# A change to a kernel

A Trainium2 kernel in raw Bass for eight cores. Each change is traced through the code before it is run; then its result is given, and at the end why.

## The reference

~~~python
import numpy as np
import jax
import jax.numpy as jnp
def _softmax(x, axis=-1):
    return jax.nn.softmax(x, axis=axis)
def _gelu(x):
    return jax.nn.gelu(x, approximate=True)
def _silu(x):
    return jax.nn.silu(x)
def _sigmoid(x):
    return jax.nn.sigmoid(x)
def _layernorm(x, axis=-1, eps=1e-5):
    m = jnp.mean(x, axis=axis, keepdims=True)
    v = jnp.var(x, axis=axis, keepdims=True)
    return (x - m) / jnp.sqrt(v + eps)
def _scatter_add(tgt, idx, src, axis=0):
    return tgt.at[idx].add(src)
def _segment_sum(src, seg, n):
    return jax.ops.segment_sum(src, seg, n)
kernel_name = 'mk_sandwich_d1_jaxref_1024_98165c'
def setup_inputs(seed: int = 0):
    np.random.seed(seed)
    _w = jnp.asarray
    def _L0_attn_setup():
        import jax, jax.numpy as jnp
        import numpy as np
        DIM = 1024
        STATE_DIM = 256
        SEL_HIDDEN = 512
        BATCH = 4
        SEQ = 4096
        key = jax.random.key(seed)
        ks = jax.random.split(key, 6)
        x = jax.random.normal(ks[0], (BATCH, SEQ, DIM), dtype=jnp.float32)
        W_in = jax.random.normal(ks[1], (STATE_DIM, DIM), dtype=jnp.float32) / np.sqrt(DIM)
        W_sel_in = jax.random.normal(ks[2], (SEL_HIDDEN, DIM), dtype=jnp.float32) / np.sqrt(DIM)
        W_sel_out = jax.random.normal(ks[3], (4 * STATE_DIM, SEL_HIDDEN), dtype=jnp.float32) / np.sqrt(SEL_HIDDEN)
        W_out = jax.random.normal(ks[4], (DIM, STATE_DIM), dtype=jnp.float32) / np.sqrt(STATE_DIM)
        d_param = jnp.ones((STATE_DIM,), dtype=jnp.float32)
        return {'x': x, 'W_in': W_in, 'W_sel_in': W_sel_in, 'W_sel_out': W_sel_out, 'W_out': W_out, 'd_param': d_param}
    _L0_attn_in = _L0_attn_setup()
    def _L0_ffn_setup():
        import jax, jax.numpy as jnp
        import numpy as np
        B, S, D_MODEL, D_HIDDEN = (4, 2048, 1024, 4096)
        def act_quant(x):
            scale = 127.0 / jnp.clip(jnp.max(jnp.abs(x), axis=-1, keepdims=True), 1e-05)
            return jnp.clip(jnp.round(x * scale), -128, 127) / scale
        def weight_quant(w):
            scale = 1.0 / jnp.clip(jnp.mean(jnp.abs(w)), 1e-05)
            return jnp.clip(jnp.round(w * scale), -1, 1) / scale
        def bit_linear(x, w):
            xq = x + jax.lax.stop_gradient(act_quant(x) - x)
            wq = w + jax.lax.stop_gradient(weight_quant(w) - w)
            return jnp.einsum('bsd,hd->bsh', xq, wq)
        def depthwise_conv1d(x_bcl, w, b):
            y = jax.lax.conv_general_dilated(x_bcl, w, window_strides=(1,), padding=[(1, 1)], dimension_numbers=('NCH', 'OIH', 'NCH'), feature_group_count=x_bcl.shape[1])
            return y + b[None, :, None]
        key = jax.random.key(seed)
        ks = jax.random.split(key, 5)
        lim1 = 1.0 / np.sqrt(D_MODEL)
        lim2 = 1.0 / np.sqrt(D_HIDDEN)
        limc = 1.0 / np.sqrt(3.0)
        return {'x': jax.random.normal(ks[0], (B, S, D_MODEL), dtype=jnp.float32), 'w1': jax.random.uniform(ks[1], (D_HIDDEN, D_MODEL), jnp.float32, -lim1, lim1), 'conv_w': jax.random.uniform(ks[2], (D_HIDDEN, 1, 3), jnp.float32, -limc, limc), 'conv_b': jax.random.uniform(ks[3], (D_HIDDEN,), jnp.float32, -limc, limc), 'w2': jax.random.uniform(ks[4], (D_MODEL, D_HIDDEN), jnp.float32, -lim2, lim2)}
    _L0_ffn_in = _L0_ffn_setup()
    _d = {
        "L0_attn_x": _L0_attn_in["x"],
        "L0_attn_W_in": _L0_attn_in["W_in"],
        "L0_attn_W_sel_in": _L0_attn_in["W_sel_in"],
        "L0_attn_W_sel_out": _L0_attn_in["W_sel_out"],
        "L0_attn_W_out": _L0_attn_in["W_out"],
        "L0_attn_d_param": _L0_attn_in["d_param"],
        "L0_ffn_w1": _L0_ffn_in["w1"],
        "L0_ffn_conv_w": _L0_ffn_in["conv_w"],
        "L0_ffn_conv_b": _L0_ffn_in["conv_b"],
        "L0_ffn_w2": _L0_ffn_in["w2"],
    }
    _x0 = _d["L0_attn_x"]
    _d["L0_attn_x"] = jax.random.normal(jax.random.fold_in(jax.random.key(seed), 1), (8, 4096, 1024), dtype=_x0.dtype)
    del _x0
    return _d
def reference(L0_attn_x, L0_attn_W_in, L0_attn_W_sel_in, L0_attn_W_sel_out, L0_attn_W_out, L0_attn_d_param, L0_ffn_w1, L0_ffn_conv_w, L0_ffn_conv_b, L0_ffn_w2):
    def _L0_attn_ref(x, W_in, W_sel_in, W_sel_out, W_out, d_param):
        import jax, jax.numpy as jnp
        import numpy as np
        DIM = 1024
        STATE_DIM = 256
        SEL_HIDDEN = 512
        BATCH = 4
        SEQ = 4096
        u = jnp.einsum('btd,nd->btn', x, W_in)
        sel_h = jax.nn.silu(jnp.einsum('btd,hd->bth', x, W_sel_in))
        gates = jnp.einsum('bth,gh->btg', sel_h, W_sel_out)
        a_raw, b_raw, c_raw, d_raw = jnp.split(gates, 4, axis=-1)
        a = jax.nn.sigmoid(a_raw)
        b = jnp.tanh(b_raw)
        c = jnp.tanh(c_raw)
        dg = jax.nn.sigmoid(d_raw)
        bu = b * u
        aT = jnp.swapaxes(a, 0, 1)
        buT = jnp.swapaxes(bu, 0, 1)
        h0 = jnp.zeros((x.shape[0], W_in.shape[0]), dtype=x.dtype)
        def step(h_prev, ab):
            a_t, bu_t = ab
            h_t = a_t * h_prev + bu_t
            return (h_t, h_t)
        _, hT = jax.lax.scan(step, h0, (aT, buT))
        h = jnp.swapaxes(hT, 0, 1)
        y = c * h + d_param[None, None, :] * dg * u
        return jnp.einsum('btn,dn->btd', y, W_out)
    def _L0_ffn_ref(x, w1, conv_w, conv_b, w2):
        import jax, jax.numpy as jnp
        import numpy as np
        B, S, D_MODEL, D_HIDDEN = (4, 2048, 1024, 4096)
        def act_quant(x):
            scale = 127.0 / jnp.clip(jnp.max(jnp.abs(x), axis=-1, keepdims=True), 1e-05)
            return jnp.clip(jnp.round(x * scale), -128, 127) / scale
        def weight_quant(w):
            scale = 1.0 / jnp.clip(jnp.mean(jnp.abs(w)), 1e-05)
            return jnp.clip(jnp.round(w * scale), -1, 1) / scale
        def bit_linear(x, w):
            xq = x + jax.lax.stop_gradient(act_quant(x) - x)
            wq = w + jax.lax.stop_gradient(weight_quant(w) - w)
            return jnp.einsum('bsd,hd->bsh', xq, wq)
        def depthwise_conv1d(x_bcl, w, b):
            y = jax.lax.conv_general_dilated(x_bcl, w, window_strides=(1,), padding=[(1, 1)], dimension_numbers=('NCH', 'OIH', 'NCH'), feature_group_count=x_bcl.shape[1])
            return y + b[None, :, None]
        h = bit_linear(x, w1)
        h = depthwise_conv1d(h.transpose(0, 2, 1), conv_w, conv_b)
        h = h.transpose(0, 2, 1)
        h = jax.nn.silu(h)
        return bit_linear(h, w2)
    x = L0_attn_x
    x = x + _layernorm(_L0_attn_ref(_layernorm(x, axis=-1), L0_attn_W_in, L0_attn_W_sel_in, L0_attn_W_sel_out, L0_attn_W_out, L0_attn_d_param), axis=-1)
    x = x + _layernorm(_L0_ffn_ref(_layernorm(x, axis=-1), L0_ffn_w1, L0_ffn_conv_w, L0_ffn_conv_b, L0_ffn_w2), axis=-1)
    return x
~~~

## The kernel

This version passes the check below. Parts that the changes do not touch are left out, as marked.

~~~python
import numpy as np
import concourse.bass as bass
import concourse.mybir as mybir
from contextlib import ExitStack
from concourse.bass_utils import run_bass_kernel_spmd
from concourse.alu_op_type import AluOpType as OP
F32 = mybir.dt.float32
BF16 = mybir.dt.bfloat16
F8 = mybir.dt.float8e4
AF = mybir.ActivationFunctionType
AX = mybir.AxisListType.X
D = 1024
T_TOK = 4096
HD = 4096
# ... lines 15 to 17 left out
RC = 12582912.0
NG = 32
NB = 16
NF = 8
NXS = 11
NH4 = 72
LAG = 6
class Q:
# ... lines 26 to 37 left out
    def wait(self, en, *toks):
        for s, v in self.fresh(en, toks):
            self.q[en].append(lambda e, S, s=s, v=v: e.wait_ge(S[s], v))
    def op(self, en, f, *toks, inc=True, attach=True):
        need = self.fresh(en, toks)
        on = need.pop() if need and attach and en != "t" else None
        for s, v in need:
            self.q[en].append(lambda e, S, s=s, v=v: e.wait_ge(S[s], v))
        sem = self.OWN[en] if inc else None
        if inc:
            self.cnt[sem] = self.cnt.get(sem, 0) + 1
# ... lines 49 to 54 left out
        self.q[en].append(emit)
        return (sem, self.cnt[sem]) if inc else None
    def dma(self, en, out, in_, sem, *toks):
        self.wait(en, *toks, (sem, self.cnt.get(sem, 0)))
        self.cnt[sem] = self.cnt.get(sem, 0) + 16
        self.q[en].append(lambda e, S: e.dma_start(out=out, in_=in_).then_inc(S[sem], 16))
        return (sem, self.cnt[sem])
    def all(self):
        return list(self.cnt.items())
def build_program():
# ... lines 65 to 70 left out
    w1T_h = nc.dram_tensor("w1T", [128, 8 * HD], F32, kind="ExternalInput").ap()
    w2T_h = nc.dram_tensor("w2T", [128, 32 * D], F32, kind="ExternalInput").ap()
    dp_h = nc.dram_tensor("dp", [128, 2], F32, kind="ExternalInput").ap()
    cw_h = nc.dram_tensor("cw", [128, 96], F32, kind="ExternalInput").ap()
# ... lines 75 to 81 left out
    def sb(name, cols, dt):
        at = place[0]
        place[0] = at + (cols * size[dt] + 31) // 32 * 32
        return nc.alloc_sbuf_tensor_at(name, [128, cols], dt, offset=at)
    w1q = sb("w1q", 8 * HD, F8)
    w2q_at = place[0]
    w2q = sb("w2q", 32 * D, F8)
    identf = sb("identf", 128, F32)
    identb = sb("identb", 128, BF16)
    ones = sb("ones", 128, F32)
    dp2 = sb("dp2", 2, F32)
    cwt = sb("cwt", 96, F32)
# ... lines 94 to 104 stand in the diff
    wsoT = sb("wsoT_b", 4 * D, BF16)
    woutT = sb("woutT_b", 2 * D, BF16)
    xinT = [sb("xinT%d" % k, 8 * 256, BF16) for k in range(2)]
    place[0] = both_end + 32 * 1024
    kw = [sb("kw%d" % k, D, F32) for k in range(2)]
    stgC = [sb("stgC%d" % k, D, F32) for k in range(4)]
# ... lines 111 to 113 left out
    selh = sb("selh", 4 * 256, BF16)
    u_sb = [sb("u_sb%d" % k, 512, BF16) for k in range(2)]
    ad = sb("ad", 1024, F32)
    bcg = sb("bcg", 1024, BF16)
    bu = sb("bu", 512, F32)
# ... lines 119 to 125 stand in the diff
    place[0] = w2q_at
    stg = [sb("stg%d" % k, D, F32) for k in range(8)]
    assert place[0] <= w2q_at + 32 * D
    place[0] = both_end
    h4 = sb("h4", NH4 * 512, BF16)
    xqT = [xqT0, sb("xqT1", 4096, BF16)]
# ... lines 132 to 136 left out
    amax = sb("amax", 512, BF16)
    bc2 = [sb("bc2_%d" % k, 512, BF16) for k in range(2)]
    x2q = [sb("x2q%d" % k, D, F32) for k in range(2)]
    kqB = sb("kqB", D, F32)
    xqmB = sb("xqmB", D, BF16)
# ... lines 142 to 149 stand in the diff
    assert max(a_end, b_end) <= nc.sbuf_usable_end, (a_end, b_end, nc.sbuf_usable_end)
    ps = lambda name, cols: st_.enter_context(nc.psum_tensor(name, [128, cols], F32))
    with st_:
        pF = ps("pF", 2048)
        pO = ps("pO", 1024)
        pT0 = ps("pT0", 512)
        pT1 = ps("pT1", 512)
        pT0b = pT0.ap().bitcast(BF16).rearrange("p (k t) -> p k t", k=8)
        pT1b = pT1.ap().bitcast(BF16).rearrange("p (k t) -> p k t", k=8)
# ... lines 159 to 161 left out
        rcc = consts[:, 0:1]
        nrc = consts[:, 3:4]
        one1 = ones[:, 0:1]
# ... lines 165 to 172 left out
        V = lambda f, *t, **kw_: q.op("v", f, *t, **kw_)
        A = lambda f, *t, **kw_: q.op("a", f, *t, **kw_)
        G = lambda f, *t, **kw_: q.op("g", f, *t, **kw_)
        P = lambda f, *t, **kw_: q.op("t", f, *t, **kw_)
        G(lambda e: e.memset(consts[:, 0:1], RC))
        G(lambda e: e.memset(consts[:, 1:2], -0.5))
        g_nrc = G(lambda e: e.memset(consts[:, 3:4], -RC))
        t = G(lambda e: e.memset(ones[:, :], 1.0))
        G(lambda e: e.memset(nmean[:, 0:1], 0.0))
        g_nm0 = G(lambda e: e.memset(nmean[:, NG + 1:NG + 2], 0.0))
        g_idf = G(lambda e: e.affine_select(
# ... lines 184 to 189 stand in the diff
        d_wso = q.dma("g", wsoT[:, :], wsoT_h[:, :], "wa2")
        d_small = [q.dma("sy", dp2[:, :], dp_h[:, :], "sm0"),
                   q.dma("sy", cwt[:, :], cw_h[:, :], "sm1"),
                   q.dma("sy", cbt[:, :], cb_h[:, :], "sm2")]
        v_dp2 = V(lambda e: e.tensor_scalar_mul(dp2[:, :], dp2[:, :], 0.5), d_small[0])
        Z = lambda n=NG + 2: [None] * n
        x_ld, v_st1, g_nm, g_r1, g_c, a_xn, p_t1, v_t1 = (Z(), Z(), Z(), Z(), Z(), Z(), Z(),
                                                                Z())
        p_u, p_sel, a_u, a_selh, p_bc, p_ad, a_bc, a_ad = (Z(), Z(), Z(), Z(), Z(), Z(), Z(), Z())
# ... lines 199 to 205 stand in the diff
        def load_x(gi):
            if gi >= NG:
                return
            old = gi - NXS
            x_ld[gi] = q.dma("sy", slot(gi)[:, 0:D], x_h[128 * gi:128 * (gi + 1), :],
                             "xl%d" % (gi % NXS),
                             *((a_k[old], d_x2[old], v_mx[old], a_sq[old]) if old >= 0 else ()))
        def cols(name, k, n):
            for j in range(n):
                sc(name, n * k + j)
            at = col[(name, n * k)]
            return sm[:, at:at + n]
        def ln1_stats(gi):
            X, k = slot(gi), gi % 2
            both = cols("bn1", k, 12)
            old = v_st1[gi - 2] if gi >= 2 else None
            V(lambda e: e.bn_stats(both[:, 0:6], X[:, 0:512]), x_ld[gi], old)
            t = V(lambda e: e.bn_stats(both[:, 6:12], X[:, 512:1024]))
            v_st1[gi] = V(lambda e: e.bn_aggr(X[:, D:D + 2], both), t)
        def ln1_chain(gi):
            X, r1, ee, nm = slot(gi), sc("r1", gi % 2), sc("e1", gi % 2), nmean[:, gi + 1:gi + 2]
            t = G(lambda e: e.tensor_scalar(ee, X[:, D + 1:D + 2], EPS, None, OP.add), v_st1[gi])
            g_nm[gi] = G(lambda e: e.tensor_scalar(nm, X[:, D:D + 1], -1.0, None, OP.mult))
            g_r1[gi] = G(lambda e: e.tensor_tensor(r1, ee, nhalf, OP.pow), t)
        def ln1_center(gi):
            X, nm = slot(gi), nmean[:, gi + 1:gi + 2]
            g_c[gi] = G(lambda e: e.tensor_scalar(X[:, 0:D], X[:, 0:D], nm, one1, OP.add, OP.mult), g_nm[gi])
        def ln1_xn(gi):
            a_xn[gi] = A(lambda e: e.activation(
# ... lines 235 to 241 stand in the diff
                    inc=(k == 7))
# ... lines 243 to 257 stand in the diff
            q.wait("t", d_wsel, a_bc[b - 1] if b else None)
            for m in range(4):
                for k in range(8):
                    p_sel[b] = P(lambda e, m=m, k=k: e.matmul(
                        pF[:, 256 * m:256 * (m + 1)],
                        wselT[:, 512 * k + 128 * m:512 * k + 128 * (m + 1)],
# ... lines 264 to 271 stand in the diff
        def gates_mm(b):
            def quad(at, order):
                for gi_, m in enumerate(order):
                    for k in range(4):
                        t = P(lambda e, gi_=gi_, m=m, k=k: e.matmul(
                            pF[:, at + 256 * gi_:at + 256 * (gi_ + 1)],
                            wsoT[:, 1024 * k + 128 * m:1024 * k + 128 * (m + 1)],
                            selh[:, 256 * k:256 * (k + 1)], start=(k == 0), stop=(k == 3)),
                            inc=(gi_ == 3 and k == 3))
# ... lines 281 to 287 stand in the diff
                        v_ch[b - 1] if b else None, p_bc[b])
        def ad_ev(b):
            a_ad[b] = A(lambda e: e.activation(ad[:, :], pF[:, 1024:2048], AF.Tanh, scale=0.5),
                        v_y[b - 1] if b else None, p_ad[b])
        def recur(b):
            par = b % 2
            u, h, ho, y = u_sb[par], hsc[par], hsc[1 - par], ysb[par]
            t_a = V(lambda e: e.tensor_scalar(ad[:, 0:512], ad[:, 0:512], 0.5, 0.5, OP.mult, OP.add),
                    a_ad[b], v_y[b - 1] if b else None)
            v_bu[b] = V(lambda e: e.tensor_tensor(bu[:, :], bcg[:, 0:512], u[:, :], OP.mult),
                        a_bc[b], a_u[b])
            v_du[b] = V(lambda e: e.scalar_tensor_tensor(
                ad[:, 512:1024], ad[:, 512:1024], 1.0, u[:, :], OP.add, OP.mult), a_u[b])
            for n in range(2):
                init = 0.0 if b == 0 else ho[:, 256 * n + 255:256 * n + 256]
                t = V(lambda e, n=n, init=init: e.tensor_tensor_scan(
                    h[:, 256 * n:256 * (n + 1)], ad[:, 256 * n:256 * (n + 1)],
                    bu[:, 256 * n:256 * (n + 1)], init, OP.mult, OP.add), t_a, v_bu[b])
            v_ch[b] = V(lambda e: e.tensor_tensor(ch[:, :], bcg[:, 512:1024], h[:, :], OP.mult), t)
            for n in range(2):
                v_y[b] = V(lambda e, n=n: e.scalar_tensor_tensor(
                    y[:, 256 * n:256 * (n + 1)], ad[:, 512 + 256 * n:512 + 256 * (n + 1)],
                    dp2[:, n:n + 1], ch[:, 256 * n:256 * (n + 1)], OP.mult, OP.add),
                    v_dp2, p_o[2 * b - 3] if b >= 2 else None, v_ch[b], v_du[b])
        def out_mm(gi):
            b, s = gi // 2, gi % 2
            y = ysb[b % 2]
            q.wait("t", a_wout, v_y[b], v_x2[gi - 1] if gi else None)
            for n in range(2):
                for jj in range(2):
                    p_o[gi] = P(lambda e, n=n, jj=jj: e.matmul(
# ... lines 319 to 321 left out
                        start=(n == 0), stop=(n == 1)), inc=(n == 1 and jj == 1))
# ... lines 323 to 328 left out
        def out_chain(gi):
            mv, r2, ee = cols("m2", gi % 2, 2), sc("r2", gi % 2), sc("e2", gi % 2)
            t = G(lambda e: e.tensor_scalar(ee, mv[:, 1:2], EPS, None, OP.add), v_st2[gi])
            g_r2[gi] = G(lambda e: e.tensor_tensor(r2, ee, nhalf, OP.pow), t)
        def out_res(gi):
            X = slot(gi)
            v_x2[gi] = V(lambda e: e.scalar_tensor_tensor(
                X[:, 0:D], pO[:, :], sc("r2", gi % 2), X[:, 0:D], OP.mult, OP.add),
                g_r2[gi], a_xn[gi])
# ... lines 338 to 341 left out
        def ln3_max(gi, src):
            v_mx[gi] = V(lambda e: e.tensor_reduce(sc("mx", gi % 2), src[:, 0:D], AX, OP.max,
                                                   apply_absolute_value=True),
                         v_x2[gi], xq_ld[gi])
        def ln3_sq(gi, src, jk):
            a_junk[0] = a_sq[gi] = A(lambda e: e.activation(
                jk[:, :], src[:, 0:D], AF.Square, accum_out=sc("ssq", gi % 2)),
                a_junk[0], v_x2[gi], xq_ld[gi], attach=False)
        def ln3_chain(gi):
            k = gi % 2
            e3, r3, ssq = sc("e3", k), sc("r3", k), sc("ssq", k)
            t = G(lambda e: e.tensor_scalar(e3, ssq, 1.0 / D, EPS, OP.mult, OP.add), a_sq[gi])
            g_r3[gi] = G(lambda e: e.tensor_tensor(r3, e3, nhalf, OP.pow), t)
        def ln3_fin(gi):
            k = gi % 2
            mx, r3, mab, inv, a1, g1 = [sc(n, k) for n in ("mx", "r3", "mab", "inv", "a1", "g1")]
            t = V(lambda e: e.tensor_scalar(mab, mx, r3, 1e-5, OP.mult, OP.max),
                  v_mx[gi], g_r3[gi])
            t2 = V(lambda e: e.reciprocal(inv, mab), t)
            V(lambda e: e.tensor_scalar(g1, mab, 1.0 / 127.0, None, OP.mult))
            v_a1[gi] = V(lambda e: e.tensor_scalar(a1, r3, inv, 127.0, OP.mult, OP.mult), t2)
        def quant_k(gi, src, kq):
            a_k[gi] = A(lambda e: e.activation(kq[:, :], src[:, 0:D], AF.Identity,
                                               bias=rcc, scale=sc("a1", gi % 2)),
                        v_xq[gi - 1] if gi else None, v_a1[gi])
        def quant_x(gi, kq, xqm):
# ... lines 368 to 388 stand in the diff
            while n_issued[0] < min(upto, len(order)):
                k = n_issued[0]
                h, p = order[k]
# ... lines 392 to 415 stand in the diff
                                                   apply_absolute_value=True), *toks)
            a_junk[0] = A(lambda e: e.activation(junk[:, :], S_[:, :], AF.Abs, accum_out=c),
# ... lines 418 to 446 stand in the diff
            c = sc("wom", n)
            t = V(lambda e, n=n, c=c: e.reduce_sum(c, wo_f[n][:, :], AX), d_wo)
            t = V(lambda e, c=c: e.tensor_scalar(c, c, -1.0 / D, None, OP.mult), t)
            a_wout = A(lambda e, n=n, c=c: e.activation(
                woutT[:, D * n:D * (n + 1)], wo_f[n][:, :], AF.Identity, bias=c), t)
        q.wait("a", g_nrc, a_wout)
        work = weight_work()
# ... lines 454 to 456 left out
        grp = lambda n: n if 0 <= n < NG else None
        for H in range(NG + 7):
            gT, go, gs, gk, gq = (grp(H - d) for d in (1, 6, 7, 8, 9))
            gs, gk, gq = (g if g is not None and g < 4 else None for g in (gs, gk, gq))
# ... lines 461 to 466 stand in the diff
            if gs is not None:
                ln3_sq(gs, slot(gs), junk)
                ln3_max(gs, slot(gs))
            if go is not None:
                out_mm(go)
            if gT is not None:
                ln1_T(gT)
            if H < NG:
                ln1_stats(H)
                ln1_chain(H)
            if go is not None:
                out_stats(go)
                out_chain(go)
            if H < NG:
                ln1_center(H)
# ... lines 482 to 506 stand in the diff
                out_res(go)
            if H < 8:
                next(work, None)
            if bu_ is not None:
# ... lines 511 to 520 stand in the diff
        g_re, g_sv = Z(NW // 4), Z(NW // 4)
        v_q, p_w2 = Z(NW), Z(NW)
        v_bc2, v_amax, v_g2 = Z(NF + 1), Z(NF + 1), Z(NF + 1)
        x2_ld, d_out = Z(NG + 2), Z(NG + 2)
# ... lines 525 to 539 stand in the diff
        def load_x2q(gi):
            if gi < NG:
                xq_ld[gi] = q.dma("sy", x2q[gi % 2][:, :], x2_h[128 * gi:128 * (gi + 1), :],
                                  "xq%d" % (gi % 2), a_k[gi - 2])
        def w1_mm(n):
            f, c = n // 32, n % 32
            xT = xqT[f % 2].ap().rearrange("p (g k t) -> p g k t", g=4, k=8)
            q.wait("t", a_t2[4 * f + 3], a_ev[n - 2] if n >= 2 else None)
            for k in range(8):
                p_w1[n] = P(lambda e, k=k: e.matmul(
                    bankW1[n % 2], w1q[:, HD * k + 128 * c:HD * k + 128 * (c + 1)],
                    xT[:, :, k, :], start=(k == 0), stop=(k == 7)),
                    inc=(k == 7))
        def evac(n):
            a_ev[n] = A(lambda e: e.activation(hp3[:, n % 8, 2:514], bankW1[n % 2], AF.Identity),
                        *((v_stt[n - 8], a_bt[n - 8], g_sv[n // 4 - 2]) if n >= 8 else ()), p_w1[n])
        def restore(s):
            f, c, b = s // 8, 4 * (s % 8), 4 * (s % 2)
            g_re[s] = G(lambda e: e.tensor_copy(hp3[:, b:b + 4, 0:2], hs4[:, (f + 1) % 2, c:c + 4, :]),
                        *((v_stt[4 * s - 5], a_bt[4 * s - 5]) if s >= 2 else ()),
                        g_sv[s - 8] if f else g_z)
        def save(s):
            f, c, b = s // 8, 4 * (s % 8), 4 * (s % 2)
            g_sv[s] = G(lambda e: e.tensor_copy(hs4[:, f % 2, c:c + 4, :], hp3[:, b:b + 4, 512:514]),
                        g_re[s - 8] if f else None, a_ev[4 * s + 3])
        def tap1(n):
            c = n % 32
            a_bt[n] = A(lambda e: e.activation(bt[n % 3][:, :], hp3[:, n % 8, 1:513], AF.Identity,
                                               scale=cwt[:, 3 * c + 1:3 * c + 2]),
                        v_cv[n - 3] if n >= 3 else None, a_ev[n], g_re[n // 4])
        def conv0(n):
            c, H_ = n % 32, h43[:, ring(n), :]
            old = n - NH4
            v_ts[n] = V(lambda e: e.tensor_scalar(H_, hp3[:, n % 8, 0:512], cwt[:, 3 * c:3 * c + 1],
                                                  cbt[:, c:c + 1], OP.mult, OP.add),
                        p_w2[32 * (old // 32) + 24 + (old % 32) // 4] if old >= 0 else None,
                        g_re[n // 4], a_ev[n])
        def conv2(n):
            c, H_ = n % 32, h43[:, ring(n), :]
            v_stt[n] = V(lambda e: e.scalar_tensor_tensor(
                H_, hp3[:, n % 8, 2:514], cwt[:, 3 * c + 2:3 * c + 3], H_, OP.mult, OP.add), v_ts[n])
        def conv1(n):
            H_ = h43[:, ring(n), :]
            v_cv[n] = V(lambda e: e.tensor_tensor(H_, H_, bt[n % 3][:, :], OP.add),
# ... lines 584 to 586 left out
        def silu(n):
            a_si[n] = a_si[n - 1] = A(lambda e: e.activation(pair(n), pair(n), AF.Silu), v_cv[n])
# ... lines 589 to 605 left out
        def absmax_T(f):
            q.wait("t", v_amax[f], v_sc[f - 1] if f else None)
# ... lines 608 to 610 left out
        def cols4(name, f):
            c = [sc(name, 4 * (f % 2) + g) for g in range(4)]
            at = col[(name, 4 * (f % 2))]
            return sm[:, at:at + 4]
        def scales(f):
# ... lines 616 to 618 left out
            t2 = V(lambda e: e.reciprocal(inv, mab), t)
            V(lambda e: e.tensor_scalar(g2, mab, wcons[:, 2:3], 1.0 / 127.0, OP.mult, OP.mult))
            v_g2[f] = v_sc[f] = V(lambda e: e.tensor_scalar(s2, inv, 127.0, None, OP.mult), t2)
        def bcast(f):
            s2 = cols4("sc2", f)
            q.wait("t", v_sc[f], pT1_free[0])
# ... lines 625 to 635 left out
        def quant_mul(m):
            f, g, j = m // 32, (m % 32) // 8, m % 8
            n = 32 * f + 4 * j + 3
            q_tok[m] = V(lambda e: e.tensor_tensor(
                piece(m), piece(m),
                bc2[f % 2][:, 128 * g:128 * (g + 1)].unsqueeze(1).to_broadcast([128, 4, 128]),
                OP.mult), a_si[n], v_mm[n], v_bc2[f])
        def quant_rnd(m):
            v_q[m] = V(lambda e: e.tensor_scalar(piece(m), piece(m), RC, -RC, OP.add, OP.add),
                       q_tok[m])
        def w2_mm(m):
# ... lines 647 to 649 left out
            q.wait("t", v_q[m], *(v_w2q[4 * j:4 * j + 4] if m < 8 else ()),
                   a_fa[Gx - 2] if Gx >= 2 and j == 0 else None)
            for c in range(4 * j, 4 * j + 4):
                for jj in range(2):
                    p_w2[m] = P(lambda e, c=c, jj=jj: e.matmul(
                        pb[:, 512 * jj:512 * (jj + 1)],
                        h43[:, ring(32 * f + c), 128 * g:128 * (g + 1)],
                        w2q[:, D * c + 512 * jj:D * c + 512 * (jj + 1)],
                        start=(c == 0), stop=(c == 31)), inc=(c == 4 * j + 3 and jj == 1))
        def rows(Gx):
            if Gx == 0:
                return 1, 128, 0
            if Gx == NG:
                return 0, 1, T_TOK - 1
            return 0, 128, 128 * Gx - 1
        def load_x2(Gx):
            if Gx > NG:
# ... lines 667 to 671 left out
        def fin_stats(Gx):
            np_ = 1 if Gx == NG else 128
# ... lines 674 to 679 left out
            V(lambda e: e.bn_stats(sm[0:np_, c0:c0 + 6], pb[0:np_, 0:512]),
              v_fs[Gx - 1] if Gx else None, p_w2[8 * Gx + 7] if Gx < NG else p_last[0])
# ... lines 682 to 684 left out
        def fin_chain(Gx):
            np_ = 1 if Gx == NG else 128
            f, g, k = Gx // 4, Gx % 4, Gx % 2
            if Gx == NG:
                g2 = sc("g2x")[0:1, :]
            else:
                g2 = cols4("g2", f)[:, g:g + 1]
            mF, vF = sc("mF", 0)[0:np_, :], sc("mF", 1)[0:np_, :]
            eF, rs, rF, bF = [sc(n, k)[0:np_, :] for n in ("eF", "rsF", "rF", "bF")]
# ... lines 694 to 700 stand in the diff
            t = G(lambda e: e.tensor_scalar(bF, mF, rF, m1, OP.mult, OP.subtract), t)
            g_fc[Gx] = G(lambda e: e.tensor_scalar(bF, bF, -1.0, None, OP.mult), t)
        def fin_apply(Gx):
            np_ = 1 if Gx == NG else 128
            k = Gx % 2
            pb, Y, X2 = pairW2[Gx % 2], yev[Gx % 2], x2r[Gx % 2]
            a_fa[Gx] = A(lambda e: e.activation(
                Y[0:np_, :], pb[0:np_, :], AF.Identity, bias=sc("bF", k)[0:np_, :],
                scale=sc("rF", k)[0:np_, :]),
                d_out[Gx - 2] if Gx >= 2 else fin_ready[0], g_fc[Gx])
            g_fo[Gx] = G(lambda e: e.tensor_tensor(Y[0:np_, :], Y[0:np_, :], X2[0:np_, 0:D], OP.add),
# ... lines 712 to 716 left out
        p_last, v_lastg, v_hxq = [None], [None], [None]
        def last_hidden():
            cw3 = cwt.ap().rearrange("p (c j) -> p c j", j=3)
            h0, h1 = hs4[:, (NF - 1) % 2, :, 0], hs4[:, (NF - 1) % 2, :, 1]
            X0, X1 = hx[:, 0:32], hx[:, 32:64]
            t0 = V(lambda e: e.tensor_tensor(X0, h0, cw3[:, :, 0], OP.mult), g_sv[NW // 4 - 1])
            t1 = V(lambda e: e.tensor_tensor(X1, h1, cw3[:, :, 1], OP.mult))
            t0 = V(lambda e: e.tensor_tensor(X0, X0, cbt[:, :], OP.add), t0)
            t0 = V(lambda e: e.tensor_tensor(X0, X0, X1, OP.add), t0, t1)
            t0 = A(lambda e: e.activation(X0, X0, AF.Silu), t0)
            mc = sc("mxx")
            t1 = V(lambda e: e.tensor_reduce(mc, X0, AX, OP.max, apply_absolute_value=True), t0)
            t1 = P(lambda e: e.matmul(pT0[0:1, 0:128], mc, identf[:, :], start=True, stop=True),
                   t1, v_sc[NF - 1])
            m1, i1, s1, g1 = [sc(n)[0:1, :] for n in ("mabx", "invx", "scx", "g2x")]
            t1 = V(lambda e: e.tensor_reduce(m1, pT0[0:1, 0:128], AX, OP.max), t1)
            t1 = V(lambda e: e.tensor_scalar(m1, m1, 1e-5, None, OP.max), t1)
            t2 = V(lambda e: e.reciprocal(i1, m1), t1)
            v_lastg[0] = V(lambda e: e.tensor_scalar(g1, m1, wcons[0:1, 2:3], 1.0 / 127.0,
                                                     OP.mult, OP.mult))
            t2 = V(lambda e: e.tensor_scalar(s1, i1, 127.0, None, OP.mult), t2)
            t2 = P(lambda e: e.matmul(pT1[:, 0:1], ones[0:1, :], s1, start=True, stop=True),
                   t2, v_bc2[NF - 1])
            t2 = V(lambda e: e.tensor_copy(mc, pT1[:, 0:1]), t2)
            t2 = V(lambda e: e.tensor_scalar(X0, X0, mc, RC, OP.mult, OP.add), t2)
            v_hxq[0] = V(lambda e: e.tensor_scalar(hxq[:, :], X0, -RC, None, OP.add), t2)
        def last_mm():
            pb = pairW2[NG % 2]
            q.wait("t", v_hxq[0], a_fa[NG - 2])
            for c in range(32):
                for jj in range(2):
                    p_last[0] = P(lambda e, c=c, jj=jj: e.matmul(
                        pb[0:1, 512 * jj:512 * (jj + 1)], hxq[:, c:c + 1],
                        w2q[:, D * c + 512 * jj:D * c + 512 * (jj + 1)],
                        start=(c == 0), stop=(c == 31)), inc=(c == 31 and jj == 1))
# ... lines 752 to 754 left out
        for n in range(NW + 32 + LAG + 8):
# ... lines 756 to 775 left out
            gq, r = 4 + n // 8, n % 8
            if gq < NG:
                if r == 1:
                    ln3_sq(gq, x2q[gq % 2], junkB)
                    ln3_max(gq, x2q[gq % 2])
                if r == 2:
                    ln3_chain(gq)
                if r == 3:
                    ln3_fin(gq)
                    quant_k(gq, x2q[gq % 2], kqB)
                    load_x2q(gq + 2)
# ... lines 787 to 795 stand in the diff
            mx = n - 3 if n % 2 == 0 and 0 <= n - 3 < NW else None
            if mq is not None:
                quant_mul(mq)
            if cv is not None:
                conv0(cv)
            if mx is not None:
                minmax(mx, 0)
            if mq is not None:
                quant_rnd(mq)
            if cv is not None:
                conv2(cv)
            if mx is not None:
                minmax(mx, 1)
            if cv is not None:
# ... lines 810 to 814 left out
            next(work, None)
            if n == 31:
                q.wait("v", v_w2q[31], wk_free[127], *kw_free)
# ... lines 818 to 824 left out
            if m >= 8 and m % 8 == 0 and m // 8 - 1 < NG:
                fin_stats(m // 8 - 1)
                fin_chain(m // 8 - 1)
            if m >= 10 and m % 8 == 2 and (m - 10) // 8 < NG:
                fin_apply((m - 10) // 8)
            if m >= 11 and m % 8 == 3 and (m - 11) // 8 < NG:
# ... lines 831 to 834 left out
        fin_stats(NG)
        fin_chain(NG)
        fin_apply(NG)
        fin_store(NG)
        q.wait("sy", *q.all())
# ... lines 840 to 862 left out
def _host_layout(inputs):
# ... lines 864 to 875 left out
    cw = np.asarray(inputs["L0_ffn_conv_w"], f32)[:, 0, :]
# ... lines 877 to 899 left out
~~~

## The check

Each version is built for the chip and then run in the instruction-level simulator with its race detector on. The run must end, and the outputs must be finite and agree with the reference within bounds. A version can fail by a data race, a semaphore race, a deadlock, NaN or inf, wrong values, a read of memory that it has not written, or a refusal by the build. The simulator fills memory that was never written with NaN and refuses most reads of bytes that still belong to an earlier tile. The race detector takes semaphore waits and drains, with what follows from them, as order. Queue order serves between TensorE's matmuls and transposes, except in the row-tile case below; on another engine it does not order a compute instruction's write after an earlier compute instruction's read, whatever the distance. It also counts as data races, when nothing orders them, two engines on one PSUM bank and 32-partition quadrant, reads included; two matmuls from different row tiles of one tiling mode into one bank and quadrant; and two Pool instructions in which different Q7 cores both read or both write the same 16 partitions, the cores being counted from each operand's start partition. A wait on an engine's compute instruction covers its earlier compute instructions. Most reads of SBUF or PSUM bytes last written under another tensor's name are refused, padding included.

## Change 1, to the kernel above

~~~diff
--- before.py
+++ after.py
@@ -94,11 +94,13 @@
     cbt = sb("cbt", 32, F32)
     wcons = sb("wcons", 4, F32)
     consts = sb("consts", 8, F32)
-    wsum = sb("wsum", 36, F32)
+    wsum = sb("wsum", 128, F32)
     nmean = sb("nmean", NG + 2, F32)
     meanS = sb("meanS", NG + 1, F32)
     sm = sb("sm", 256, F32)
     xqT0 = sb("xqT0", 4096, BF16)
+    shift = sb("shift", 128, F32)
+    wrap = sb("wrap", 128, F32)
     both_end = place[0]
     winT = sb("winT_b", 8 * NST, BF16)
     wselT = sb("wselT_b", 8 * SEL, BF16)
@@ -119,7 +121,7 @@
     hsc = [sb("hsc%d" % k, 512, F32) for k in range(2)]
     ch = sb("ch", 512, F32)
     ysb = [sb("ysb%d" % k, 512, BF16) for k in range(2)]
-    kqA = sb("kqA", D, F32)
+    kqA = stgC[3]
     xqmA = sb("xqmA", D, BF16)
     junk = sb("junk", D, BF16)
     a_end = place[0]
@@ -142,8 +144,6 @@
     junkB = sb("junkB", D, BF16)
     hx = sb("hx", 64, F32)
     hxq = sb("hxq", 32, BF16)
-    shift = sb("shift", 128, F32)
-    wrap = sb("wrap", 128, F32)
     yev = [sb("yev%d" % k, D, F32) for k in range(2)]
     x2r = [sb("x2r%d" % k, D, F32) for k in range(2)]
     b_end = place[0]
@@ -184,6 +184,10 @@
             identf[:, :], ones[:, :], [[1, 128]], OP.is_equal, 0.0,
             base=0, channel_multiplier=-1), t)
         q.wait("g", g_idf)
+        g_sh = G(lambda e: e.affine_select(shift[:, :], ones[:, :], [[1, 128]], OP.is_equal, 0.0,
+                                           base=-1, channel_multiplier=-1))
+        g_wr = G(lambda e: e.affine_select(wrap[:, :], ones[:, :], [[1, 128]], OP.is_equal, 0.0,
+                                           base=127, channel_multiplier=-1))
         v_idb = V(lambda e: e.tensor_copy(identb[:, :], identf[:, :]), g_idf)
         d_win = q.dma("g", winT[:, :], winT_h[:, :], "wa0")
         d_wsel = q.dma("g", wselT[:, :], wselT_h[:, :], "wa1")
@@ -199,7 +203,7 @@
         v_bu, v_du, v_ch, v_y = Z(), Z(), Z(), Z()
         p_o, v_st2, g_r2, v_x2, d_x2 = Z(), Z(), Z(), Z(), Z()
         v_mx, a_sq, g_r3, v_a1, a_k, v_xq, p_t2, a_t2 = Z(), Z(), Z(), Z(), Z(), Z(), Z(), Z()
-        pT1_free = [None]
+        pT0_free, pT1_free = [None], [None]
         a_junk = [None]
         def slot(gi):
             return xs[gi % NXS]
@@ -235,7 +239,7 @@
                 xn[gi % 2][:, :], slot(gi)[:, 0:D], AF.Identity, scale=sc("r1", gi % 2)),
                 p_t1[gi - 2] if gi >= 2 else None, g_r1[gi], g_c[gi])
         def ln1_T(gi):
-            q.wait("t", v_idb, a_xn[gi], v_t1[gi - 1] if gi else None)
+            q.wait("t", v_idb, a_xn[gi], pT0_free[0])
             for k in range(8):
                 p_t1[gi] = P(lambda e, k=k: e.transpose(
                     pT0b[:, k, :], xn[gi % 2][:, 128 * k:128 * (k + 1)], identb[:, :]),
@@ -243,15 +247,15 @@
         def ln1_Tev(gi):
             b, s = gi // 2, gi % 2
             dst = xinT[b % 2].ap().rearrange("p (k t) -> p k t", k=8)[:, :, 128 * s:128 * (s + 1)]
-            v_t1[gi] = V(lambda e: e.tensor_copy(dst, pT0b[:, :, :]),
+            pT0_free[0] = v_t1[gi] = V(lambda e: e.tensor_copy(dst, pT0b[:, :, :]),
                          p_sel[b - 2] if b >= 2 else None, p_t1[gi])
         def usel_mm(b):
             xT = xinT[b % 2]
-            q.wait("t", v_t1[2 * b + 1], d_win, a_ad[b - 1] if b else None)
+            q.wait("t", v_t1[2 * b + 1], d_win, pT1_free[0])
             for n in range(2):
                 for k in range(8):
                     p_u[b] = P(lambda e, n=n, k=k: e.matmul(
-                        pF[:, 1024 + 256 * n:1024 + 256 * (n + 1)],
+                        pT1[:, 256 * n:256 * (n + 1)],
                         winT[:, 256 * k + 128 * n:256 * k + 128 * (n + 1)],
                         xT[:, 256 * k:256 * (k + 1)], start=(k == 0), stop=(k == 7)),
                         inc=(n == 1 and k == 7))
@@ -264,8 +268,8 @@
                         xT[:, 256 * k:256 * (k + 1)], start=(k == 0), stop=(k == 7)),
                         inc=(m == 3 and k == 7))
         def u_ev(b):
-            a_u[b] = A(lambda e: e.activation(u_sb[b % 2][:, :], pF[:, 1024:1536], AF.Identity),
-                       v_du[b - 2] if b >= 2 else None, p_u[b])
+            pT1_free[0] = a_u[b] = A(lambda e: e.activation(u_sb[b % 2][:, :], pT1[:, :], AF.Identity),
+                                     v_du[b - 2] if b >= 2 else None, p_u[b])
         def selh_ev(b):
             a_selh[b] = A(lambda e: e.activation(selh[:, :], pF[:, 0:1024], AF.Silu),
                           p_ad[b - 1] if b else None, p_sel[b])
@@ -281,7 +285,7 @@
                 return t
             q.wait("t", d_wso, a_selh[b])
             p_bc[b] = quad(0, (2, 3, 4, 5))
-            q.wait("t", a_u[b])
+            q.wait("t", a_ad[b - 1] if b else None)
             p_ad[b] = quad(1024, (0, 1, 6, 7))
         def bc_ev(b):
             a_bc[b] = A(lambda e: e.activation(bcg[:, :], pF[:, 0:1024], AF.Tanh),
@@ -368,21 +372,22 @@
             v_xq[gi] = V(lambda e: e.tensor_scalar(xqm[:, :], kq[:, :], -RC, sc("g1", gi % 2),
                                                    OP.add, OP.mult),
                          p_t2[gi - 1] if gi else None, a_k[gi])
-        def quant_T(gi, xqm):
-            q.wait("t", v_xq[gi], pT1_free[0])
+        def quant_T(gi, xqm, bank, free):
+            q.wait("t", v_xq[gi], free[0])
             for c in range(8):
                 p_t2[gi] = P(lambda e, c=c: e.transpose(
-                    pT1b[:, c, :], xqm[:, 128 * c:128 * (c + 1)], identb[:, :]),
+                    bank[:, c, :], xqm[:, 128 * c:128 * (c + 1)], identb[:, :]),
                     inc=(c == 7))
-        def quant_Tev(gi, dst, *toks):
-            pT1_free[0] = a_t2[gi] = A(lambda e: e.activation(
-                dst.rearrange("p (k t) -> p k t", k=8), pT1b[:, :, :], AF.Identity),
+        def quant_Tev(gi, dst, bank, free, *toks):
+            free[0] = a_t2[gi] = A(lambda e: e.activation(
+                dst.rearrange("p (k t) -> p k t", k=8), bank[:, :, :], AF.Identity),
                 p_t2[gi], *toks)
         v_w1q, v_w2q, v_mean = Z(34), Z(34), {}
         wk_free, n_issued = {}, [0]
-        order = ([(0, p) for p in range(32)] + [(h, p) for p in range(32) for h in (1, 2)]
-                 + [(3, p) for p in range(32)])
-        landed = {}
+        order = ([(0, p) for p in range(32)] + [(2, p) for p in range(3)]
+                 + [t_ for p in range(29) for t_ in ((1, p), (2, p + 3))]
+                 + [(1, p) for p in range(29, 32)] + [(3, p) for p in range(32)])
+        landed, p_mean = {}, []
         def stage(k):
             return (stg[k % 8], "wp%d" % (k % 8)) if k < 96 else (stgC[k % 4], "wc%d" % (k % 4))
         def issue(upto):
@@ -392,24 +397,37 @@
                 src = w1T_h if h < 2 else w2T_h
                 S_, sem = stage(k)
                 landed[k] = q.dma("sy", S_[:, :], src[:, D * p:D * (p + 1)], sem,
-                                  wk_free.get(k - 8 if k < 96 else k - 4 if k >= 100 else None))
+                                  wk_free.get(k - 8 if k < 96 else k - 4 if k >= 100 else None),
+                                  v_xq[3] if k == 99 else None)
                 n_issued[0] += 1
-        def mean_of(parts, k):
-            t = V(lambda e: e.reduce_sum(wsum[:, 32 + k:33 + k], wsum[:, 0:32], AX), *parts)
-            t = P(lambda e: e.matmul(pT1[:, 0:1], ones[:, :], wsum[:, 32 + k:33 + k],
-                                     start=True, stop=True), t, pT1_free[0])
-            t = V(lambda e: e.tensor_scalar(wcons[:, 2 * k:2 * k + 1], pT1[:, 0:1],
-                                            1.0 / (D * HD), 1e-5, OP.mult, OP.max), t)
-            pT1_free[0] = t
-            return V(lambda e: e.reciprocal(wcons[:, 2 * k + 1:2 * k + 2],
-                                            wcons[:, 2 * k:2 * k + 1]), t)
-        def rounded(k, dst, src, scale, *toks):
-            kf = kw[k % 2]
-            wk_free[k] = G(lambda e: e.tensor_scalar(kf[:, :], src[:, :], scale, rcc,
-                                                     OP.mult, OP.add), kw_free[k % 2], landed[k], *toks)
-            kw_free[k % 2] = A(lambda e: e.activation(dst, kf[:, :], AF.Sign, bias=nrc,
-                                                      saturate=False), wk_free[k])
-            return kw_free[k % 2]
+        def mean_begin(parts, k):
+            at = 64 * k
+            t = V(lambda e: e.reduce_sum(wsum[:, at + 32:at + 33], wsum[:, at:at + 32], AX), *parts)
+            p_mean.append(P(lambda e: e.matmul(pT0[:, 0:1], ones[:, :], wsum[:, at + 32:at + 33],
+                                               start=True, stop=True), t, pT0_free[0]))
+        def mean_end(k):
+            pT0_free[0] = t = V(lambda e: e.tensor_scalar(
+                wcons[:, 2 * k:2 * k + 1], pT0[:, 0:1], 1.0 / (D * HD), 1e-5, OP.mult, OP.max),
+                p_mean[k])
+            v_mean[k] = V(lambda e: e.reciprocal(wcons[:, 2 * k + 1:2 * k + 2],
+                                                 wcons[:, 2 * k:2 * k + 1]), t)
+            if k == 0:
+                v_mean["cw"] = V(lambda e: e.tensor_scalar(
+                    cwt[:, :], cwt[:, :], wcons[:, 0:1], None, OP.mult), d_small[1], v_mean[0])
+        n_kw = [0]
+        late = []
+        def rounded(k, dst, src, scale, put, *toks):
+            r = n_kw[0] % 2
+            n_kw[0] += 1
+            kf = kw[r]
+            wk_free[k] = t = G(lambda e: e.tensor_scalar(kf[:, :], src[:, :], scale, rcc,
+                                                         OP.mult, OP.add),
+                               kw_free[r], landed[k], *toks)
+            def sign():
+                kw_free[r] = A(lambda e: e.activation(dst, kf[:, :], AF.Sign, bias=nrc,
+                                                      saturate=False), t)
+                put(kw_free[r])
+            late.append(sign)
         def abs_sum(c, S_, on_v, *toks):
             if on_v:
                 return V(lambda e: e.tensor_reduce(c, S_[:, :], AX, OP.add,
@@ -418,29 +436,41 @@
                           a_junk[0], *toks, attach=False)
             return a_junk[0]
         kw_free = [None, None]
+        kw_free = [None, None]
         def weight_work():
-            sums, rk = [], 0
+            sums = []
             for k, (h, p) in enumerate(order):
                 issue(k + 8 if k < 88 else 100 if k < 96 else k + 4)
                 S_ = stage(k)[0]
+                while late:
+                    late.pop(0)()
                 if h in (0, 2):
-                    t = abs_sum(wsum[:, p:p + 1], S_, False, v_mean.get(0) if h else None,
-                                landed[k])
-                    wk_free[k] = t
-                    sums.append(t)
+                    wk_free[k] = abs_sum(wsum[:, 64 * (h // 2) + p:64 * (h // 2) + p + 1], S_, False,
+                                         landed[k])
+                    sums.append(wk_free[k])
                 elif h == 1:
-                    v_w1q[p] = rounded(k, w1q[:, D * p:D * (p + 1)], S_, wcons[:, 1:2], v_mean[0])
+                    rounded(k, w1q[:, D * p:D * (p + 1)], S_, wcons[:, 1:2],
+                            lambda t, p=p: v_w1q.__setitem__(p, t), v_mean[0])
                 else:
-                    v_w2q[p] = rounded(k, w2q[:, D * p:D * (p + 1)], S_, wcons[:, 3:4], v_mean[1],
-                                       wk_free[88 + p // 4])
+                    rounded(k, w2q[:, D * p:D * (p + 1)], S_, wcons[:, 3:4],
+                            lambda t, p=p: v_w2q.__setitem__(p, t), v_mean[1],
+                            wk_free[88 + p // 4])
                 if p == 31 and h in (0, 2):
-                    v_mean[h // 2] = mean_of(sums, h // 2)
+                    mean_begin(sums, h // 2)
                     sums = []
-                    if h == 0:
-                        v_mean["cw"] = V(lambda e: e.tensor_scalar(
-                            cwt[:, :], cwt[:, :], wcons[:, 0:1], None, OP.mult),
-                            d_small[1], v_mean[0])
                 yield
+            while late:
+                late.pop(0)()
+            yield
+        def mean_late():
+            P(lambda e: e.matmul(pT1[:, 0:NG + 1], shift[:, :], nmean[:, 1:NG + 2],
+                                 start=True, stop=False),
+              g_sh, g_wr, g_nm0, g_nm[NG - 1], pT1_free[0], inc=False)
+            t = P(lambda e: e.matmul(pT1[:, 0:NG + 1], wrap[:, :], nmean[:, 0:NG + 1],
+                                     start=False, stop=True))
+            pT1_free[0] = v_mS[0] = V(lambda e: e.tensor_scalar(
+                meanS[:, :], pT1[:, 0:NG + 1], -1.0, None, OP.mult), t)
+        v_mS = [None]
         wo_f = (kqA, kw[0])
         for n in range(2):
             d_wo = q.dma("sy", wo_f[n][:, :], woutT_h[:, D * n:D * (n + 1)], "wa3")
@@ -461,6 +491,8 @@
             bu_ = (H - 3) // 2 if H % 2 == 1 and 0 <= (H - 3) // 2 < NB else None
             bg = (H - 4) // 2 if H % 2 == 0 and 0 <= (H - 4) // 2 < NB else None
             br = (H - 5) // 2 if H % 2 == 1 and 0 <= (H - 5) // 2 < NB else None
+            if p_mean and len(p_mean) - 1 not in v_mean:
+                mean_end(len(p_mean) - 1)
             load_x(H + 2)
             if grp(H - 7) is not None:
                 store_x2(H - 7)
@@ -482,25 +514,26 @@
             if gT is not None:
                 ln1_Tev(gT)
             if gq is not None:
-                quant_T(gq, xqmA)
+                quant_T(gq, xqmA, pT0b, pT0_free)
+                quant_Tev(gq, xqT0[:, D * gq:D * (gq + 1)], pT0b, pT0_free)
             if gk is not None:
                 quant_k(gk, slot(gk), kqA)
                 quant_x(gk, kqA, xqmA)
-            next(work, None)
+            if H < NG + 3:
+                next(work, None)
             if bu_ is not None:
                 usel_mm(bu_)
                 u_ev(bu_)
             if bg is not None:
                 gates_mm(bg)
                 bc_ev(bg)
-            if gq is not None:
-                quant_Tev(gq, xqT0[:, D * gq:D * (gq + 1)])
             if H < NG:
                 ln1_xn(H)
             if gs is not None:
                 ln3_chain(gs)
                 ln3_fin(gs)
-            next(work, None)
+            if H < NG + 3:
+                next(work, None)
             if br is not None:
                 recur(br)
             if go is not None:
@@ -511,10 +544,12 @@
                 selh_ev(bu_)
             if bg is not None:
                 ad_ev(bg)
-            if H < 8 or H % 2:
+            if H < 8 or H % 2 and H < NG:
                 next(work, None)
+            if H == NG + 2:
+                mean_late()
         for en in ("sy", "v", "a", "g", "t"):
-            q.wait(en, *q.all())
+            q.wait(en, *[t for t in q.all() if t[0][:2] != "wc"])
         NW = 32 * NF
         p_w1, a_ev, a_bt, v_ts, v_stt, v_cv, a_si, v_mm = (Z(NW), Z(NW), Z(NW), Z(NW), Z(NW),
                                                          Z(NW), Z(NW), Z(NW))
@@ -525,15 +560,6 @@
         v_fs, g_fc, a_fa, g_fo = Z(NG + 2), Z(NG + 2), Z(NG + 2), Z(NG + 2)
         bankW1 = [pO[:, 0:512], pO[:, 512:1024]]
         pairW2 = [pF[:, 0:1024], pF[:, 1024:2048]]
-        t = G(lambda e: e.affine_select(shift[:, :], ones[:, :], [[1, 128]], OP.is_equal, 0.0,
-                                        base=-1, channel_multiplier=-1))
-        t2 = G(lambda e: e.affine_select(wrap[:, :], ones[:, :], [[1, 128]], OP.is_equal, 0.0,
-                                         base=127, channel_multiplier=-1))
-        P(lambda e: e.matmul(pT1[:, 0:NG + 1], shift[:, :], nmean[:, 1:NG + 2],
-                             start=True, stop=False), t, t2, inc=False)
-        t = P(lambda e: e.matmul(pT1[:, 0:NG + 1], wrap[:, :], nmean[:, 0:NG + 1],
-                                 start=False, stop=True))
-        pT1_free[0] = v_mS = V(lambda e: e.tensor_scalar(meanS[:, :], pT1[:, 0:NG + 1], -1.0, None, OP.mult), t)
         g_z = G(lambda e: e.memset(hs4[:, 1, :, :], 0.0))
         def ring(n):
             return n % NH4
@@ -694,7 +720,7 @@
             m1 = meanS[0:np_, Gx:Gx + 1]
             old = a_fa[Gx - 2] if Gx >= 2 else None
             t = G(lambda e: e.tensor_scalar(eF, vF, g2, g2, OP.mult, OP.mult), v_fs[Gx],
-                  v_g2[f] if Gx < NG else v_lastg[0], old, v_mS)
+                  v_g2[f] if Gx < NG else v_lastg[0], old, v_mS[0])
             t = G(lambda e: e.tensor_scalar(eF, eF, EPS, None, OP.add), t)
             t = G(lambda e: e.tensor_tensor(rs, eF, nhalf[0:np_, :], OP.pow), t)
             t = G(lambda e: e.tensor_scalar(rF, rs, g2, None, OP.mult), t)
@@ -787,9 +813,9 @@
                 if r == 4:
                     quant_x(gq, kqB, xqmB)
                 if r == 5:
-                    quant_T(gq, xqmB)
+                    quant_T(gq, xqmB, pT1b, pT1_free)
                 if r == 6:
-                    quant_Tev(gq, xqT[gq // 4 % 2][:, D * (gq % 4):D * (gq % 4 + 1)],
+                    quant_Tev(gq, xqT[gq // 4 % 2][:, D * (gq % 4):D * (gq % 4 + 1)], pT1b, pT1_free,
                               p_w1[32 * (gq // 4 - 2) + 31] if gq >= 8 else None)
             cv = n - 1 if 0 <= n - 1 < NW else None
             mq = m + 1 if 0 <= m + 1 < NW else None
~~~

### Trace

1. The diff in order.
- `wsum` grows to 128 columns. `shift` and `wrap` move into the shared area. `kqA` becomes an alias of `stgC[3]`.
- The two `affine_select` calls move to the start.
- `pT0_free` is added. `ln1_T` and `ln1_Tev` use it.
- The u matmul moves from `pF[:, 1024:1536]` to bank `pT1`. `usel_mm` waits `pT1_free`. The wait before `p_ad` becomes `a_ad[b - 1]`.
- `quant_T` and `quant_Tev` take a bank: `pT0b` in phase A, `pT1b` in phase B.
- The interleaved weight `order` now runs the (2, p) items three ahead, DMA 99 waits `v_xq[3]`, the mean is split into begin and end, and the Sign is deferred through `late`.
- `mean_late` runs at H == 34. Some `next(work)` calls get guards. The phase barrier leaves out the "wc" semaphores. `v_mS` becomes a list.

2. Space. Phase A loses 4096 bytes and gains 1024 + (512 − 160) = 1376. Phase B loses 1024 and gains 1376, a net of +352. Lines 132 to 136 are left out, so the phase B total cannot be formed. Growth is small and this remains a small risk.

3. `kqA` is `stgC[3]`. Is a read made under another name? Both names are one tensor object, so no. Its writers are the W_out load, `quant_k` for groups 0 to 3 at H = 8 to 11, then DMA 99 and every fourth DMA after it. The last phase A reader is `quant_x(3)` at H = 11, token `v_xq[3]`. DMA 99 is issued at item k = 88 by `issue(... 100 if k < 96 ...)`. That item must come after H = 11, or the token is None.

4. Count the `next(work)` calls, taking none from hidden lines 454 to 456. For H < 8 there are two guarded calls, the retained `if H < 8`, and `H < 8 or ...`: 4 × 8 = 32. H = 8 to 31 gives 24 × 2 + 12 = 60, so 92 in all. H = 32, 33 and 34 bring 94, 96 and 98. Item 88 is call 89, in H = 30, so `v_xq[3]` exists by then. It waited for `a_k[3]`, so it covers the write as well.

5. Order list: 32 + 3 + 58 + 3 + 32 = 128. Index 35 is (1,0), 92 is (2,31), 95 is (1,31) and 96 is (3,0). Is `v_mean[0]` present when item 35 asks for it? Item 31 is call 32, the last of H = 7. `mean_end(0)` opens H = 8, and item 35 is call 36 in H = 9. For the second mean, item 92 is call 93 in H = 32, `mean_end(1)` opens H = 33, and item 96 is call 97 in H = 34. Both dictionary entries exist before use.

6. `w1_mm` has no wait on `v_w1q` and relies on the barrier. The Sign of item 95 is deferred to the start of item 96, call 97, in H = 34. That is before `q.wait(en, ...)`, so the barrier covers all of `w1q`.

7. Phase B: `wk_free[127]` and `v_w2q[31]` are needed at n == 31. After 98 calls, n = 0 makes call 99, and n = 29 makes call 128 (item 127). Then n = 30 makes call 129, which flushes the last Sign through the trailing `while late`. Both tokens exist one trip early. Extra hidden calls would only advance this.

8. Does the barrier without "wc" leave a DMA racing with `h4`? The five weight tiles before `kw` take 4096 + 8192 + 8192 + 4096 + 8192 = 32768 bytes, taking NST = 256 and SEL = 512 from the reference. So `kw` lies at 32 to 40 KiB and `stgC` at 40 to 56 KiB above `both_end`, which are ring entries 32 to 39 and 40 to 55. The first write there is `conv0(32)` at n = 33. Vector already holds `q.wait("v", v_w2q[31], wk_free[127], *kw_free)` from n = 31. The Pool read of piece 127 waited for its landing, and earlier Pool ops for theirs, so the DMAs are ordered transitively.

9. Staging reuse. DMA k below 96 waits `wk_free` of k − 8, and item k issues at most k + 7, so it needs item k − 1, which is done. DMA 100 is issued at item 97 with `wk_free[96]`, set at once by Pool although the Sign is late. `w2q` piece p overlies `stg[p // 4]`, whose last user is item 88 + p // 4, and that token is passed.

10. `kw` rotation by `n_kw`. Each item flushes `late` before calling `rounded`, so `kw_free[r]` holds the Sign of two roundings earlier. The Sign waits for Pool token `t`. On first use of `kw[0]`, which held W_out, Pool waits `v_mean[0]`. That token follows Activation sums issued after the wait on `a_wout`. Defining `kw_free` twice before any call is harmless.

11. `wsum`: the first half uses columns 0 to 31 with its sum at 32, the second uses 64 to 95 with its sum at 96. They are disjoint, so the removed `v_mean.get(0)` wait guarded nothing that still exists. Each part is written before the `reduce_sum` that waits on `*parts`.

12. Bank `pT0`. Within one H the order is `mean_end`, `ln1_T`, `ln1_Tev`, `quant_T`, `quant_Tev`, then the work calls with `mean_begin`. Every writer waits `pT0_free[0]`, and every reader stores its token there, except in the gap between `mean_begin` and `mean_end`. Can another writer enter that gap? No `pT0` user follows the first work call in an H, and `mean_end` opens the next H. At H = 9, `quant_T(0)` waits `v_t1[8]`, and `ln1_T(9)` at H = 10 waits `a_t2[0]`. The PSUM page of the Trainium skill makes two engines in one bank and quadrant a collision even for reads; these chains exclude it.

13. Bank `pT1`. `usel_mm(b)` waits `a_u[b - 1]`. The last, b = 15, is at H = 33. `mean_late` at H = 34 waits `pT1_free`, then sets it to `v_mS[0]`, which `quant_T(4)` takes up. It also waits `g_sh`, `g_wr`, `g_nm0` and `g_nm[31]`, so both matrices and all 34 `nmean` columns are written. Its pair is start then accumulate, with nothing else in that bank between.

14. `pF`. Is the upper half protected now that u is gone? `p_ad[b]` waits `a_ad[b - 1]`, its only reader. The lower half keeps `a_bc[b - 1]` before sel and `a_selh[b]` before bc. `u_sb` reuse waits `v_du[b - 2]`, issued after the `v_bu` read. `selh` still waits `p_ad[b - 1]`.

15. `xqmA`: `quant_x(H - 8)` comes after `quant_T(H - 9)` in program order and waits its `p_t2`. The moved selects read `ones` after `q.wait("g", g_idf)`, are Pool work on SBUF, and start at partition 0.

16. Deadlock. Every token waited on was emitted earlier in program order, and a deferred Sign gives out no token before it is emitted. No cycle can form.

17. No fault was found, so the forecast is a pass. The riskiest access is the in-flight stgC traffic past the barrier, closed by `q.wait("v", v_w2q[31], wk_free[127], *kw_free)`, with one trip to spare. What remains is the phase B space total and the left-out lines.

Verdict before the run: it passes the check (chance of passing: 88 in 100).

### Result

The version passed the check. It also gave the right result on a Trainium2 chip.

## Why change 1 passed

A near version produced NaN or inf:

~~~text
NonfiniteError: pT1 has 255 nan elements, 0.194549560546875%
~~~

From that version to this one (the hunks that bear on the fault; 4 others are left out):

~~~diff
--- before.py
+++ after.py
@@ -204,5 +204,5 @@
         p_o, v_st2, g_r2, v_x2, d_x2 = Z(), Z(), Z(), Z(), Z()
         v_mx, a_sq, g_r3, v_a1, a_k, v_xq, p_t2, a_t2 = Z(), Z(), Z(), Z(), Z(), Z(), Z(), Z()
-        pT1_free = [None]
+        pT0_free, pT1_free = [None], [None]
         a_junk = [None]
         def slot(gi):
@@ -240,5 +240,5 @@
                 p_t1[gi - 2] if gi >= 2 else None, g_r1[gi], g_c[gi])
         def ln1_T(gi):
-            q.wait("t", v_idb, a_xn[gi], v_t1[gi - 1] if gi else None)
+            q.wait("t", v_idb, a_xn[gi], pT0_free[0])
             for k in range(8):
                 p_t1[gi] = P(lambda e, k=k: e.transpose(
@@ -248,5 +248,5 @@
             b, s = gi // 2, gi % 2
             dst = xinT[b % 2].ap().rearrange("p (k t) -> p k t", k=8)[:, :, 128 * s:128 * (s + 1)]
-            v_t1[gi] = V(lambda e: e.tensor_copy(dst, pT0b[:, :, :]),
+            pT0_free[0] = v_t1[gi] = V(lambda e: e.tensor_copy(dst, pT0b[:, :, :]),
                          p_sel[b - 2] if b >= 2 else None, p_t1[gi])
         def usel_mm(b):
@@ -373,13 +373,13 @@
                                                    OP.add, OP.mult),
                          p_t2[gi - 1] if gi else None, a_k[gi])
-        def quant_T(gi, xqm):
-            q.wait("t", v_xq[gi], pT1_free[0])
+        def quant_T(gi, xqm, bank, free):
+            q.wait("t", v_xq[gi], free[0])
             for c in range(8):
                 p_t2[gi] = P(lambda e, c=c: e.transpose(
-                    pT1b[:, c, :], xqm[:, 128 * c:128 * (c + 1)], identb[:, :]),
+                    bank[:, c, :], xqm[:, 128 * c:128 * (c + 1)], identb[:, :]),
                     inc=(c == 7))
-        def quant_Tev(gi, dst, *toks):
-            pT1_free[0] = a_t2[gi] = A(lambda e: e.activation(
-                dst.rearrange("p (k t) -> p k t", k=8), pT1b[:, :, :], AF.Identity),
+        def quant_Tev(gi, dst, bank, free, *toks):
+            free[0] = a_t2[gi] = A(lambda e: e.activation(
+                dst.rearrange("p (k t) -> p k t", k=8), bank[:, :, :], AF.Identity),
                 p_t2[gi], *toks)
         v_w1q, v_w2q, v_mean = Z(34), Z(34), {}
@@ -518,5 +515,6 @@
                 ln1_Tev(gT)
             if gq is not None:
-                quant_T(gq, xqmA)
+                quant_T(gq, xqmA, pT0b, pT0_free)
+                quant_Tev(gq, xqT0[:, D * gq:D * (gq + 1)], pT0b, pT0_free)
             if gk is not None:
                 quant_k(gk, slot(gk), kqA)
@@ -530,6 +528,4 @@
                 gates_mm(bg)
                 bc_ev(bg)
-            if gq is not None:
-                quant_Tev(gq, xqT0[:, D * gq:D * (gq + 1)])
             if H < NG:
                 ln1_xn(H)
~~~

In phase A the `u` matmuls now fill `pT1` on odd H, the bank the passing kernel used there for `quant_T` and `mean_of` while `u` sat in `pF[:, 1024:1536]`. The near version kept `quant_T(gq, xqmA)` on `pT1b` and called `quant_Tev` only after `usel_mm`, `u_ev`, `gates_mm` and `bc_ev`. At H = 9, `quant_T(0)` fills `pT1b`. `usel_mm(3)` then waits `pT1_free[0]`, which only `quant_Tev` moves past the transposes, and overwrites the bank. `quant_Tev(0)` then reads fp32 `u` as bf16.

The message fits. 255 of 131072 elements is 0.1945 %, and 131072 is 128 × 1024, the bf16 view. Its 65536 low halves are nearly random bits, and one in 256 has an all-ones exponent: about 256, nearly all NaN. The message names no pair, so H = 9 is likely rather than shown.

This version calls `quant_T(gq, xqmA, pT0b, pT0_free)` with its `quant_Tev` on the next line, so no writer enters between. `ln1_T` waits `pT0_free[0]`, and `ln1_Tev` stores its token there. The deciding rule comes from the code: a bank's pending reader must be covered, here by the bank's free token, before another writer is issued.

The trace in hindsight. The forecast was right. Steps 12 and 13 decided it: `pT0` goes from `ln1_T`, `ln1_Tev` to `quant_T`, `quant_Tev`, each on the free token, while phase A leaves `pT1` to `u` until `mean_late`. Recounted against the code: the 92 calls by H = 31, call 89 in H = 30, items 35, 92, 95 and 96, the 32768 bytes before `kw`, and the net +352. One description is wrong: the 32768 bytes that step 8 gives to five weight tiles are four weight tiles and the two `xinT` buffers, and `place[0] = both_end + 32 * 1024` fixes the start of `kw` directly. No conclusion changes. Step 17 ranked the in-flight `stgC` loads as riskiest, while the near failure lay in bank sharing, which step 13 did not test against a pending `quant_Tev`. The pass settles the phase B space total that step 2 left open. Step 4 took no calls from the left-out lines.

To carry over. When a PSUM bank gets a new user, list every write issued between an existing user's write and its evacuation, and check that the free token each one waits on already covers that evacuation.
